# A change to a kernel

A Trainium2 kernel in Tile for eight cores. Each change is traced through the code before it is run; then its result is given, and at the end why.

## The inputs

From the reference program:

~~~python
kernel_name = 'mk_conv_preact_d2_conv_nchw512_8a238e'
~~~

The reference program's inputs, by name, type and shape, before any split over the cores:

~~~text
x: bfloat16 [8, 512, 32, 32]
L0_conv_cv1_w: bfloat16 [512, 512, 1, 1]
L0_conv_cv1_bn: bfloat16 [4, 512]
L0_conv_cv2_w: bfloat16 [512, 1024, 1, 1]
L0_conv_cv2_bn: bfloat16 [4, 512]
L0_conv_m_cv1_w: bfloat16 [2, 256, 256, 3, 3]
L0_conv_m_cv1_bn: bfloat16 [2, 4, 256]
L0_conv_m_qkv_w: bfloat16 [2, 768, 256, 1, 1]
L0_conv_m_rw: bfloat16 [2, 1, 4, 64, 1, 32]
L0_conv_m_rh: bfloat16 [2, 1, 4, 64, 32, 1]
L0_conv_m_cv2_w: bfloat16 [2, 256, 256, 1, 1]
L0_conv_m_cv2_bn: bfloat16 [2, 4, 256]
L1_conv_conv: bfloat16 [512, 512, 1, 1]
L1_conv_S: bfloat16 [512, 16]
L1_conv_T: bfloat16 [512, 16]
~~~

## The kernel

This version passes the check below. Parts that the changes do not touch are left out, as marked.

~~~python
import functools
from contextlib import ExitStack
from concourse import mybir
from concourse.libnrt import (
    PhysicalAddress,
    get_dma_mask_from_physical,
    logical_to_physical_core_id,
)
BF = mybir.dt.bfloat16
F32 = mybir.dt.float32
ALU = mybir.AluOpType
ACTF = mybir.ActivationFunctionType
AX = mybir.AxisListType
ET = mybir.EngineType
ALL = [list(range(8))]
LIMIT = 60.0
QK2 = (LIMIT * 8.0) ** 2
PIECES = [(0, c, c + 256) for c in range(0, 1024, 256)] + [(m, c, c + 512) for m in (1, 2, 3) for c in (0, 512)]
ICR = [(0, 12), (12, 12), (24, 8)]
def input_shard_spec():
    return {
        "x": (("core_a", "core_b", "hbm"), None, None, None),
        "L0_conv_m_cv1_w": ("hbm", "core_a", "core_b", None, None),
        "L0_conv_m_qkv_w": ("hbm", "core_a", "core_b", None, None),
        "L0_conv_m_cv2_w": ("hbm", "core_a", "core_b", None, None),
        "L0_conv_cv2_w": (None, ("core_a", "core_b", "hbm"), None, None),
        "L1_conv_conv": (None, ("core_a", "core_b"), None, None),
        "L1_conv_S": (("core_a", "core_b"), None),
    }
@functools.cache
def _to_rank0(node_id_4):
    phys = [logical_to_physical_core_id(lg, node_id_4, trn_type="TRN2") for lg in range(128)]
    plan = {}
    for lg, ps in enumerate(phys):
        r = lg % 8
        pd = phys[lg - r]
        plan[ps] = (r, pd, get_dma_mask_from_physical(ps, pd) if r else 0)
    return tuple(plan[p] for p in range(128))
def kernel(tc, ins, outs):
    with tc.sbuf_pool(name="flag", bufs=1) as flag:
        safe = flag.tile([1, 1], mybir.dt.int32, name="all_safe")
        with ExitStack() as es:
            _Kernel(tc, ins, outs[0], es, safe).run()
        ok = tc.nc.values_load(safe[:], min_val=0, max_val=1)
        with tc.If(ok == 0):
            with ExitStack() as es:
                _Kernel(tc, ins, outs[0], es, None).run()
class _Kernel:
    def __init__(self, tc, ins, out, es, all_safe):
        self.all_safe = all_safe
        self.with_max = all_safe is None
        self.tc, self.nc, self.ins, self.out, self.es = tc, tc.nc, ins, out, es
        nc = self.nc
        self.pe, self.act, self.dve, self.pool, self.sp = nc.tensor, nc.scalar, nc.vector, nc.gpsimd, nc.sync
        tag = "_max" if self.with_max else ""
        self.stream = "with_max" if self.with_max else None
        self.cst = es.enter_context(tc.sbuf_pool(name="cst" + tag, bufs=1))
        self.ovp = es.enter_context(tc.sbuf_pool(name="ovp" + tag, bufs=1))
        self.ov_at = 0
        self.wrk = es.enter_context(tc.sbuf_pool(name="wrk" + tag, bufs=2))
        self.psS = es.enter_context(tc.psum_pool(name="psS" + tag, bufs=2))
        self.psA = es.enter_context(tc.psum_pool(name="psA" + tag, bufs=1))
        self.psM = es.enter_context(tc.psum_pool(name="psM" + tag, bufs=2))
    def ct(self, shape, dt, name, tag=None):
        return self.cst.tile(shape, dt, name=name, tag=tag or name)
    def ov(self, shape, dt, name):
        t = self.ovp.tile(shape, dt, name=name, offset=self.ov_at)
        n = mybir.dt.size(dt)
        for d in shape[1:]:
            n *= d
        self.ov_at += (n + 31) // 32 * 32
        return t
    def wt(self, shape, dt, name, **k):
        return self.wrk.tile(shape, dt, name=name, tag=k.pop("tag", name), **k)
    def loads(self):
        ct, ins, sp, act = self.ct, self.ins, self.sp, self.act
        self.x = [ct([128, 1024], BF, f"x{c}") for c in range(4)]
        xin = ins["x"][0].rearrange("(c p) h w -> c p (h w)", p=128)
        self.bnr = self.ov([64, 128], BF, "bnr")
        self.w1n = self.ov([128, 4, 512], BF, "w1n")
        self.mw1n = self.ov([128, 1152], BF, "mw1n")
        self.qkvn = self.ov([128, 3, 128], BF, "qkvn")
        self.mw2n = self.ov([128, 128], BF, "mw2n")
        self.w2n = self.ov([128, 4, 128], BF, "w2n")
        self.wLn = self.ov([128, 4, 128], BF, "wLn")
        self.rwt = ct([128, 2, 2, 32], BF, "rwt")
        self.rht = ct([128, 2, 2, 32], BF, "rht")
        self.stt = self.ov([128, 5, 16], BF, "stt")
        pool = self.pool
        def ld(c):
            sp.dma_start(out=self.x[c][:], in_=xin[c])
        ld(0)
        sp.dma_start(out=self.mw1n[:], in_=ins["L0_conv_m_cv1_w"][0].rearrange("p i a b -> p (i a b)"))
        for c in (3, 1, 2):
            ld(c)
        sp.dma_start(out=self.bnr[0:16], in_=ins["L0_conv_cv1_bn"].rearrange("a (t p) -> (a t) p", p=128))
        sp.dma_start(out=self.bnr[16:32], in_=ins["L0_conv_cv2_bn"].rearrange("a (t p) -> (a t) p", p=128))
        sp.dma_start(out=self.bnr[32:48], in_=ins["L0_conv_m_cv1_bn"].rearrange("n a (t p) -> (n a t) p", p=128))
        sp.dma_start(out=self.bnr[48:64], in_=ins["L0_conv_m_cv2_bn"].rearrange("n a (t p) -> (n a t) p", p=128))
        sp.dma_start(out=self.w1n[:], in_=ins["L0_conv_cv1_w"].rearrange("(t p) i a b -> p t (i a b)", p=128))
    def late_loads(self):
        ins, sp = self.ins, self.sp
        self.dve.memset(self.qkvn[:, :, 0:1], 0.0)
        sp.dma_start(out=self.qkvn[:], in_=ins["L0_conv_m_qkv_w"][0].rearrange("(t p) i a b -> p t (i a b)", p=128))
        sp.dma_start(out=self.mw2n[:], in_=ins["L0_conv_m_cv2_w"][0].rearrange("p i a b -> p (i a b)"))
        sp.dma_start(out=self.stt[:, 0], in_=ins["L1_conv_S"][:, :])
        sp.dma_start(out=self.stt[:, 1:5], in_=ins["L1_conv_T"].rearrange("(t p) g -> p t g", p=128))
        for n in range(2):
            sp.dma_start(out=self.rwt[:, n], in_=ins["L0_conv_m_rw"][n, 0].rearrange("h d a f -> (h d) (a f)").rearrange("(t p) f -> p t f", p=128))
            sp.dma_start(out=self.rht[:, n], in_=ins["L0_conv_m_rh"][n, 0].rearrange("h d f a -> (h d) (f a)").rearrange("(t p) f -> p t f", p=128))
        sp.dma_start(out=self.w2n[:], in_=ins["L0_conv_cv2_w"].rearrange("(t p) i a b -> p t (i a b)", p=128))
        sp.dma_start(out=self.wLn[:], in_=ins["L1_conv_conv"].rearrange("(t p) i a b -> p t (i a b)", p=128))
    def constants(self):
        ct, pool, dve = self.ct, self.pool, self.dve
        self.identf = ct([128, 128], F32, "identf")
        self.ident = ct([128, 128], BF, "ident")
        pool.memset(self.identf[:], 1.0)
        pool.affine_select(out=self.identf[:], in_=self.identf[:], pattern=[[-1, 128]], base=0,
                           channel_multiplier=1, compare_op=ALU.is_equal, fill=0.0)
        pool.tensor_copy(self.ident[:], self.identf[:])
        self.gavg = ct([128, 128], F32, "gavg")
        pool.memset(self.gavg[:], 1.0 / 16.0)
        gv = self.gavg[:].rearrange("p (g s) -> p g s", s=16)
        pool.affine_select(out=gv, in_=gv, pattern=[[-16, 8], [0, 16]], base=0, channel_multiplier=1,
                           compare_op=ALU.is_ge, fill=0.0)
        pool.affine_select(out=gv, in_=gv, pattern=[[16, 8], [0, 16]], base=15, channel_multiplier=-1,
                           compare_op=ALU.is_ge, fill=0.0)
        self.onesf = ct([128, 128], F32, "onesf")
        pool.memset(self.onesf[:], 1.0)
        self.gavg2 = ct([128, 128], F32, "gavg2")
        pool.tensor_scalar(self.gavg2[:], self.gavg[:], 1.0 / 1024.0, None, op0=ALU.mult)
        self.onesb = ct([128, 128], BF, "onesb")
        pool.memset(self.onesb[:], 1.0)
        self.heads = ct([128, 2], BF, "heads")
        pool.memset(self.heads[:], 0.0)
        pool.memset(self.heads[0:64, 0:1], 1.0)
        pool.memset(self.heads[64:128, 1:2], 1.0)
        self.nrm = ct([128, 2, 2, 2, 2], F32, "nrm")
        self.myok = ct([128, 4], F32, "myok")
        pool.memset(self.myok[:], 1.0)
        self.warm = ct([128, 512], BF, "warm")
        self.dve.memset(self.warm[:], 0.0)
    def constants2(self):
        ct, pool = self.ct, self.pool
        self.yp = [[ct([128, 34, 34], BF, f"yp{n}{k}") for k in range(2)] for n in range(3)]
        for n in range(3):
            for k in range(2):
                self.border(self.yp[n][k])
        self.v = ct([128, 8, 4, 65], BF, "v")
        pool.memset(self.v[:, :, :, 64:65], 1.0)
        self.iota = self.ov([128, 512], F32, "l_iota")
        pool.iota(self.iota[:], pattern=[[1, 512]], base=0, channel_multiplier=0, allow_small_or_imprecise_dtypes=True)
        self.own = ct([128, 4], F32, "l_own")
        pool.iota(self.own[:], pattern=[[128, 4]], base=0, channel_multiplier=1, allow_small_or_imprecise_dtypes=True)
    def border(self, y):
        self.pool.memset(y[:, 0:34:33, :], 0.0)
        self.pool.memset(y[:, 1:33, 0:34:33], 0.0)
    def warm_up(self, n):
        ps = self.psA.tile([128, 512], F32, name="pwu", tag="a1")
        for _ in range(n):
            self.pe.matmul(ps[:], lhsT=self.warm[:, 0:128], rhs=self.warm[:], start=True, stop=True)
    def rel_pos(self, n):
        self.rsum = self.ct([128, 2, 1024], BF, f"rsum{n}", tag="rsum")
        self.dve.memset(self.rsum[:, :, 0:1], 0.0)
        for p in range(2):
            self.pool.tensor_tensor(self.rsum[:, p].rearrange("q (a b) -> q a b", b=32),
                                    self.rht[:, n, p, :].unsqueeze(2).to_broadcast([128, 32, 32]),
                                    self.rwt[:, n, p, :].unsqueeze(1).to_broadcast([128, 32, 32]), op=ALU.add)
    def bn_prep(self):
        ct, pe, dve, act, pool = self.ct, self.pe, self.dve, self.act, self.pool
        bnT = self.psA.tile([128, 64], BF, name="bnT", tag="a1")
        pe.transpose(bnT[:], self.bnr[:], self.ident[0:64, 0:64])
        bn = ct([128, 64], F32, "bn")
        act.copy(bn[:], bnT[:])
        yield
        self.bns = ct([128, 16], F32, "bns")
        self.bnb = ct([128, 16], F32, "bnb")
        self.hs = ct([128, 16], F32, "hs")
        self.hb = ct([128, 16], F32, "hb")
        var = ct([128, 16], F32, "bnv")
        bns, bnb = self.bns, self.bnb
        a = bn[:, 0:32].rearrange("p (s a t) -> p s a t", s=2, a=4)
        b = bn[:, 32:64].rearrange("p (s a t) -> p s a t", s=4, a=4)
        def v4(t):
            return t[:, 0:8].rearrange("p (s t) -> p s t", s=2), t[:, 8:16].rearrange("p (s t) -> p s t", s=4)
        va, vb = v4(var)
        pool.tensor_scalar(va, a[:, :, 3], 0.001, None, op0=ALU.add)
        pool.tensor_scalar(vb, b[:, :, 3], 0.001, None, op0=ALU.add)
        act.activation(var[:], var[:], ACTF.Sqrt)
        yield
        dve.reciprocal(var[:], var[:])
        for src, (vv, ss, bb) in ((a, [v4(t)[0] for t in (var, bns, bnb)]), (b, [v4(t)[1] for t in (var, bns, bnb)])):
            pool.tensor_tensor(ss, src[:, :, 0], vv, op=ALU.mult)
            pool.tensor_tensor(bb, src[:, :, 2], ss, op=ALU.mult)
            pool.tensor_tensor(bb, src[:, :, 1], bb, op=ALU.subtract)
        pool.tensor_scalar(self.hs[:], bns[:], 0.5, None, op0=ALU.mult)
        pool.tensor_scalar(self.hb[:], bnb[:], 0.5, None, op0=ALU.mult)
    def gn_coef(self, mom, k, name):
        dve, wt = self.dve, self.wt
        gp = self.psA.tile([128, k, 2], F32, name=f"gp{name}", tag="a0")
        self.pe.matmul(gp[:].rearrange("p a b -> p (a b)"), lhsT=self.gavg[:], rhs=mom[:].rearrange("p a b -> p (a b)"),
                       start=True, stop=True)
        return self.gn_tail(gp, k, name)
    def gn_tail(self, g, k, name):
        dve, wt = self.dve, self.wt
        v = wt([128, k], F32, f"v{name}")
        self.act.activation(v[:], g[:, :, 0], ACTF.Square)
        dve.tensor_sub(v[:], g[:, :, 1], v[:])
        dve.tensor_scalar(v[:], v[:], 0.0, 1e-5, op0=ALU.max, op1=ALU.add)
        rstd = wt([128, k], F32, f"rs{name}")
        self.act.activation(v[:], v[:], ACTF.Sqrt)
        dve.reciprocal(rstd[:], v[:])
        nb = wt([128, k], F32, f"nb{name}")
        dve.scalar_tensor_tensor(nb[:], g[:, :, 0], -1.0, rstd[:], op0=ALU.mult, op1=ALU.mult)
        return rstd, nb
    def gn1(self):
        dve, act, wt = self.dve, self.act, self.wt
        mv = wt([128, 4, 2], F32, "mv1")
        scr = wt([128, 1024], BF, "scr1", tag="hh", bufs=4)
        sq = wt([128, 2], F32, "sq1")
        dum = wt([128, 1], F32, "dum")
        act.activation(dum[:], self.warm[:, 0:1], ACTF.Sqrt)
        self.warm_up(7)
        def stats(c):
            st = wt([128, 2, 6], F32, f"st{c}")
            for h in range(2):
                dve.bn_stats(st[:, h], self.x[c][:, h * 512:(h + 1) * 512])
            dve.bn_aggr(mv[:, c], st[:].rearrange("p a b -> p (a b)"))
        stats(0)
        src = self.mw1n[:].rearrange("p (i k) -> p i k", k=9)
        dst = self.sh1[:].rearrange("p (k o) -> p k o", o=128)
        for k0, k1 in ((0, 4), (4, 9)):
            self.transposes([src[:, :, k] for k in range(k0, k1)], dst[:, k0:k1], [dve])
        self.share(0, self.g1, self.sh1)
        bnp = self.bn_prep()
        act.activation(scr[:], self.x[3][:], ACTF.Square, accum_out=sq[:, 1:2])
        next(bnp)
        act.activation(scr[:], self.x[3][:], ACTF.Identity, accum_out=sq[:, 0:1])
        stats(1)
        next(bnp)
        stats(2)
        m2 = wt([128, 3], F32, "m21")
        dve.tensor_mul(m2[:], mv[:, 0:3, 0], mv[:, 0:3, 0])
        dve.tensor_scalar_mul(mv[:, 3], sq[:], 1.0 / 1024.0)
        dve.tensor_add(mv[:, 0:3, 1], mv[:, 0:3, 1], m2[:])
        for _ in bnp:
            pass
        self.late_loads()
        w1b = [self.w1n[:, ot, it * 128:(it + 1) * 128] for it in range(4) for ot in range(4)]
        w1T = self.w1T[:].rearrange("p a b o -> p (a b) o")
        self.warm_up(4)
        self.transposes(w1b[:8], w1T[:, 0:8], [dve])
        rs, nb = self.gn_coef(mv, 4, "n1")
        self.transposes(w1b[8:], w1T[:, 8:16], [act])
        act.activation(dum[:], self.onesf[:, 0:1], ACTF.Silu)
        self.xn = [self.ct([128, 1024], BF, f"xn{c}") for c in range(4)]
        def norm(e, c, h):
            sl = slice(h * 512, (h + 1) * 512)
            e.tensor_scalar(self.xn[c][:, sl], self.x[c][:, sl], rs[:, c:c + 1], nb[:, c:c + 1], op0=ALU.mult, op1=ALU.add)
        norm(self.pool, 2, 1)
        for c in range(4):
            norm(dve, c, 0)
        for c in (0, 1, 3):
            norm(dve, c, 1)
    def transposes(self, blocks, dst, engs, tags=None):
        for n, s in enumerate(range(0, len(blocks), 8)):
            b = blocks[s:s + 8]
            if tags:
                pt = self.psA.tile([128, 8, 128], BF, name="pt", tag=tags[n % len(tags)])
            else:
                pt = self.psM.tile([128, 8, 128], BF, name="pt", tag="m")
            for k, ap in enumerate(b):
                self.pe.transpose(pt[:, k], ap, self.ident[:])
            e = engs[n % len(engs)]
            (self.act.copy if e is self.act else e.tensor_copy)(dst[:, s:s + len(b)], pt[:, 0:len(b)])
    def share(self, k, dst, src):
        cc = self.cc
        inc = cc.remote_dma_broadcast_einops(dst[:], src[:], remote_sem=cc.sems[k], repeat="R p f -> S p R f")
        cc.wait_inc(cc.sems[k], inc, acquire=[dst[:]])
    def l1_prep(self):
        ct, dve, act, pe, wt = self.ct, self.dve, self.act, self.pe, self.wt
        iota, own = self.iota, self.own
        stt = self.stt
        mx = ct([128, 5], F32, "l_mx")
        dve.tensor_reduce(mx[:], stt[:], axis=AX.X, op=ALU.max)
        e = ct([128, 5, 16], F32, "l_e")
        dve.tensor_tensor(e[:], stt[:], mx[:].unsqueeze(2).to_broadcast([128, 5, 16]), op=ALU.subtract)
        act.activation(e[:], e[:], ACTF.Exp)
        yield
        sm = ct([128, 5], F32, "l_sm")
        em = ct([128, 5], F32, "l_em")
        dve.tensor_reduce(sm[:], e[:], axis=AX.X, op=ALU.add)
        dve.tensor_reduce(em[:], e[:], axis=AX.X, op=ALU.max)
        gain = ct([128, 5], F32, "l_gain")
        dve.reciprocal(gain[:], sm[:])
        dve.tensor_mul(gain[:], gain[:], em[:])
        eq = ct([128, 5, 16], F32, "l_eq")
        dve.tensor_tensor(eq[:], e[:], em[:].unsqueeze(2).to_broadcast([128, 5, 16]), op=ALU.is_equal)
        dve.scalar_tensor_tensor(eq[:], eq[:], -1024.0, iota[:, 0:16].unsqueeze(1).to_broadcast([128, 5, 16]),
                                 op0=ALU.mult, op1=ALU.add)
        idx = ct([128, 5], F32, "l_idx")
        dve.tensor_reduce(idx[:], eq[:], axis=AX.X, op=ALU.min)
        dve.tensor_scalar_add(idx[:], idx[:], 1024.0)
        def row_bcast(cols, nt, dt, idm, on, name):
            dg = wt([128, 4, 128], dt, "dg", bufs=1)
            for t in range(nt):
                dve.tensor_scalar_mul(dg[:, t], idm[:], cols[:, t:t + 1])
            yield
            ps = self.psA.tile([128, nt * 128], F32, name="prow", tag="a0" if name == "t" else "a1")
            for t in range(nt):
                pe.matmul(ps[:, t * 128:(t + 1) * 128], lhsT=on[:], rhs=dg[:, t], start=True, stop=True)
            r = self.ov([128, nt * 128], F32, f"l_row{name}")
            dve.tensor_copy(r[:], ps[:])
            return r
        srow = yield from row_bcast(idx[:, 0:1], 1, F32, self.identf, self.onesf, "s")
        trow = yield from row_bcast(idx[:, 1:5], 4, F32, self.identf, self.onesf, "t")
        dve.scalar_tensor_tensor(trow[:], trow[:], 512.0, iota[:], op0=ALU.mult, op1=ALU.add)
        key = ct([128, 4], F32, "l_key")
        dve.scalar_tensor_tensor(key[:], idx[:, 1:5], 512.0, own[:], op0=ALU.mult, op1=ALU.add)
        rk = ct([128, 4], F32, "l_rk")
        for t in range(4):
            scr = wt([128, 512], F32, "l_scr", tag="th", bufs=4)
            dve.tensor_scalar(scr[:], trow[:], key[:, t:t + 1], 0.0, op0=ALU.is_lt, op1=ALU.add, accum_out=rk[:, t:t + 1])
            yield
        rrow = yield from row_bcast(rk, 4, F32, self.identf, self.onesf, "r")
        rr = ct([128, 4], F32, "l_rr")
        for t in range(4):
            scr = wt([128, 512], F32, "l_scr2", tag="hh", bufs=4)
            dve.scalar_tensor_tensor(scr[:], iota[:], rk[:, t:t + 1], rrow[:], op0=ALU.is_equal, op1=ALU.mult,
                                     accum_out=rr[:, t:t + 1])
            yield
        wm = self.ov([128, 4, 128], BF, "l_wm")
        pm = self.ov([128, 4, 512], BF, "l_pm")
        for t in range(4):
            dve.scalar_tensor_tensor(wm[:, t], srow[:], idx[:, 1 + t:2 + t], self.wLn[:, t], op0=ALU.is_equal, op1=ALU.mult)
            dve.tensor_scalar(pm[:, t], iota[:], rr[:, t:t + 1], gain[:, 1 + t:2 + t], op0=ALU.is_equal, op1=ALU.mult)
            yield
        ps = self.psM.tile([128, 512], F32, name="pwl", tag="m")
        for t in range(4):
            pe.matmul(ps[:], lhsT=wm[:, t], rhs=pm[:, t], start=(t == 0), stop=(t == 3))
        dve.tensor_scalar_mul(self.sh3[:, 512:1024], ps[:], gain[:, 0:1])
        self.share(2, self.g3, self.sh3)
    def mw1(self, n, it, k, mt):
        return self.g1[:, mt * 4 + it * 2 + n, k * 128:(k + 1) * 128]
    def qkv(self, n, it, ot):
        return self.g2[:, (ot // 3) * 4 + it * 2 + n, (ot % 3) * 128:(ot % 3 + 1) * 128]
    def mw2(self, n, it, mt):
        return self.g2[:, mt * 4 + it * 2 + n, 384:512]
    def w2(self, it, mt):
        return self.g3[:, it, mt * 128:(mt + 1) * 128]
    def wL(self, it, mt):
        return self.g3[:, 2 * it, 512 + mt * 128:512 + (mt + 1) * 128]
    def silu_steps(self, ps, w, si, done, lag=(1, 1)):
        th = self.wt([128, 512], F32, "th", bufs=4)
        hh = self.wt([128, 512], F32, "hh", bufs=4)
        self.dve.tensor_scalar(hh[:, 0:w], ps, self.hs[:, si:si + 1], self.hb[:, si:si + 1], op0=ALU.mult, op1=ALU.add)
        for _ in range(lag[0]):
            yield
        self.act.activation(th[:, 0:w], hh[:, 0:w], ACTF.Tanh)
        for _ in range(lag[1]):
            yield
        done(th[:, 0:w], hh[:, 0:w])
    def silu(self, dst, ps, si):
        self.act.activation(dst, ps, ACTF.Silu, bias=self.bnb[:, si:si + 1], scale=self.bns[:, si:si + 1])
    def cv1(self, ot, h):
        ps = self.psM.tile([128, 512], F32, name="pc1", tag="m")
        for it in range(4):
            self.pe.matmul(ps[:], lhsT=self.w1T[:, it, ot], rhs=self.xn[it][:, h * 512:(h + 1) * 512],
                           start=(it == 0), stop=(it == 3))
        if ot >= 2:
            self.silu(self.yp[0][ot - 2][:, 1 + 16 * h:17 + 16 * h, 1:33], ps[:].rearrange("p (a b) -> p a b", b=32), ot)
        else:
            self.silu(self.t1[ot][:, h * 512:(h + 1) * 512], ps[:], ot)
    def conv(self, n, mt, r0, nr, tanh, lag=(1, 1)):
        y = self.yp[n]
        box = {}
        def mm(it, k):
            if "ps" not in box:
                box["ps"] = self.psM.tile([128, 512], F32, name="pcv", tag="m")
            ps = box["ps"][:, 0:nr * 32]
            dy, dx = k // 3, k % 3
            self.pe.matmul(ps, lhsT=self.mw1(n, it, k, mt), rhs=y[it][:, r0 + dy:r0 + dy + nr, dx:dx + 32],
                           start=(it == 0 and k == 0), stop=(it == 1 and k == 8))
            if it == 1 and k == 8:
                dst = self.z[n][mt][:, r0 * 32:(r0 + nr) * 32]
                if not tanh:
                    return self.silu(dst, ps, 8 + 2 * n + mt)
                return self.silu_steps(ps, nr * 32, 8 + 2 * n + mt, lambda th, hh: self.dve.scalar_tensor_tensor(
                    dst, th, 1.0, hh, op0=ALU.add, op1=ALU.mult), lag=lag)
        return [(nr * 32 / 1950, functools.partial(mm, it, k)) for it in range(2) for k in range(9)]
    def qk(self, n, p, h, which=(0, 1)):
        sl = slice(h * 512, (h + 1) * 512)
        for wh in which:
            ps = self.psM.tile([128, 512], F32, name="pqk", tag="m")
            for it in range(2):
                self.pe.matmul(ps[:], lhsT=self.qkv(n, it, 2 * wh + p), rhs=self.z[n][it][:, sl],
                               start=(it == 0), stop=(it == 1))
            if wh == 0:
                self.dve.tensor_copy(self.q[:, p, sl], ps[:])
            else:
                self.dve.tensor_add(self.k[:, p, sl], ps[:], self.rsum[:, p, sl])
    def vv(self, n, jp):
        ps = self.psM.tile([128, 2, 4, 64], F32, name="pv", tag="m")
        for jj in range(2):
            jt = 2 * jp + jj
            for half in range(2):
                for it in range(2):
                    self.pe.matmul(ps[:, jj, 2 * half:2 * half + 2].rearrange("p a b -> p (a b)"),
                                   lhsT=self.z[n][it][:, jt * 128:(jt + 1) * 128], rhs=self.qkv(n, it, 4 + half),
                                   start=(it == 0), stop=(it == 1))
        self.dve.tensor_copy(self.v[:, 2 * jp:2 * jp + 2, :, 0:64], ps[:])
    def cv2_rhs(self, it, c):
        r0, nr = ICR[c]
        if it < 2:
            return self.t1[it][:, r0 * 32:(r0 + nr) * 32]
        return self.yp[(it - 2) // 2][it % 2][:, 1 + r0:1 + r0 + nr, 1:33]
    def cv2_mm(self, ps, mt, it, c):
        self.pe.matmul(ps, lhsT=self.w2(it, mt), rhs=self.cv2_rhs(it, c), start=(it == 0), stop=(it == 7))
    def cv2(self, mt, c):
        box = {}
        w = ICR[c][1] * 32
        def mm(it):
            if it == 0:
                box["ps"] = self.psM.tile([128, 512], F32, name="pc2", tag="m")
            self.cv2_mm(box["ps"][:, 0:w], mt, it, c)
            if it == 7:
                return self.cv2_steps(box["ps"][:, 0:w], mt, c)
        return [(w / 1950, functools.partial(mm, it)) for it in range(8)]
    def cv2_part(self, mt, c):
        box = {}
        w = ICR[c][1] * 32
        sl = slice(ICR[c][0] * 32, ICR[c][0] * 32 + w)
        def mm(it):
            if it == 0:
                box["ps"] = self.psM.tile([128, 512], F32, name="pc2", tag="m")
            self.pe.matmul(box["ps"][:, 0:w], lhsT=self.w2(it, mt), rhs=self.cv2_rhs(it, c), start=(it == 0), stop=(it == 5))
            if it == 5:
                self.part[mt] = self.wt([128, 384], BF, f"part{mt}", bufs=1)
                self.dve.tensor_copy(self.part[mt][:, 0:w], box["ps"][:, 0:w])
        return [(w / 1950, functools.partial(mm, it)) for it in range(6)]
    def cv2_steps(self, ps, mt, c):
        def done(th, hh):
            sv = self.wt([128, 384], F32, "sv", bufs=4)
            self.dve.scalar_tensor_tensor(sv[:, 0:ps.shape[-1]], th, 1.0, hh, op0=ALU.add, op1=ALU.mult)
            self.x1_sum(mt, c, sv)
        yield from self.silu_steps(ps, ps.shape[-1], 4 + mt, done, lag=(3, 2))
        yield
        yield
        self.x1_sq(mt, c)
    def x1_sum(self, mt, c, sv):
        r0, nr = ICR[c]
        sl = slice(r0 * 32, (r0 + nr) * 32)
        self.dve.scalar_tensor_tensor(self.x1[mt][:, sl], sv[:, 0:nr * 32], 1.0, self.x[mt][:, sl], op0=ALU.mult,
                                      op1=ALU.add, accum_out=self.sums[:, mt, 0, c:c + 1])
    def x1_sq(self, mt, c, dve=False):
        r0, nr = ICR[c]
        x1 = self.x1[mt][:, r0 * 32:(r0 + nr) * 32]
        scr = self.wt([128, 384], BF, "sqd" if dve else "sqs", bufs=1)
        acc = self.sums[:, mt, 1, c:c + 1]
        if dve:
            self.dve.scalar_tensor_tensor(scr[:, 0:nr * 32], x1, 1.0, x1, op0=ALU.mult, op1=ALU.mult, accum_out=acc)
        else:
            self.act.activation(scr[:, 0:nr * 32], x1, ACTF.Square, accum_out=acc)
    def norms_sq(self, n):
        if n == 0:
            ts = [self.ct([128, 2, 1024], BF, f"sq{i}", tag=f"x1{2 + i}") for i in range(2)]
            self.sq = [[t[:, p] for p in range(2)] for t in ts]
        else:
            t = self.ct([128, 2, 1024], BF, "sq2", tag="x13")
            self.sq = [[self.ct([128, 1024], BF, f"sq3{p}", tag=f"z0{p}")[:] for p in range(2)], [t[:, p] for p in range(2)]]
        for i, t in enumerate((self.q, self.k)):
            for p in range(2):
                self.pool.tensor_tensor(self.sq[i][p], t[:, p], t[:, p], op=ALU.mult)
    def norms(self, n):
        ps = self.psM.tile([128, 2, 2, 2, 8], F32, name="pn", tag="m")
        for i in range(2):
            for p in range(2):
                for b in range(8):
                    self.pe.matmul(ps[:, i, p, :, b], lhsT=self.sq[i][p][:, b * 128:(b + 1) * 128], rhs=self.heads[:],
                                   start=True, stop=True)
        self.dve.tensor_reduce(self.nrm[:, n], ps[:], axis=AX.X, op=ALU.max)
    def x1_alloc(self, ms):
        for m in ms:
            self.x1[m] = self.ct([128, 1024], F32, f"x1{m}")
    def check_bound(self):
        pe, dve, ct = self.pe, self.dve, self.ct
        ps = self.psM.tile([16, 128], F32, name="pnt", tag="m")
        pe.transpose(ps[:], self.nrm[:].rearrange("p n i a b -> p (n i a b)"), self.identf[:])
        m1 = ct([16, 1], F32, "nm1")
        dve.tensor_reduce(m1[:], ps[:], axis=AX.X, op=ALU.max)
        yield
        ps = self.psM.tile([1, 16], F32, name="pnu", tag="m")
        pe.transpose(ps[:], m1[:], self.identf[0:16, 0:16])
# ... lines 494 to 500 left out
        self.share(3, self.oks, self.myok)
        yield
    def all_ok(self):
        t = self.ct([1, 1], F32, "nall")
        self.dve.tensor_reduce(t[:], self.oks[0:1, :, 0], axis=AX.X, op=ALU.min)
        self.dve.tensor_copy(self.all_safe[:], t[:])
    def rows_with_max(self, c, p):
# ... lines 508 to 511 left out
        for ib in range(nr // 4):
            i0 = r0 * 32 + ib * 128
            for e in range(2):
                hd = slice(e * 64, (e + 1) * 64)
                ps = self.psS.tile([128, 2, 512], F32, name="pss", tag="s")
# ... lines 517 to 522 left out
                a = wt([128, 8, 128], BF, "am")
                act.activation(a[:].rearrange("p a b -> p (a b)"), ps[:].rearrange("p a b -> p (a b)"), ACTF.Exp,
                               scale=0.125, bias=mx[:])
                pt = self.psM.tile([128, 8, 128], BF, name="pt", tag="m")
# ... lines 527 to 530 left out
                po = self.psA.tile([128, 65], F32, name="pav", tag="a0")
# ... lines 532 to 536 left out
    def attention_with_max(self, n, side, fills):
# ... lines 538 to 544 left out
        for _ in side:
            pass
        self.drain(fills[1][2])
        for c in range(3):
# ... lines 549 to 555 left out
    def advance(self):
        for t in list(self.tasks):
            if next(t, self) is self:
                self.tasks.remove(t)
    def spend(self, fill, us):
        while fill and us > 0:
            c, f = fill.pop(0)
            g = f()
            us -= c
            if g is not None and next(g, self) is not self:
                self.tasks.append(g)
        return us
    def drain(self, fill, gap=1.0):
        while fill or self.tasks:
            self.advance()
            self.spend(fill, gap)
    def attention(self, n, pre, fills):
# ... lines 573 to 578 left out
        def S(s):
            c, p, jt = steps[s]
            r0, nr = ICR[c]
            w = nr * 32
            ps = self.psS.tile([128, 2, 512], F32, name="pss", tag="s")
            for e in range(2):
                pe.matmul(ps[:, e, 0:w], lhsT=k[e * 64:(e + 1) * 64, p, jt * 128:(jt + 1) * 128],
                          rhs=q[e * 64:(e + 1) * 64, p, r0 * 32:r0 * 32 + w], start=True, stop=True)
            a = self.wt([128, 2, 384], BF, "a", bufs=8)
            act.activation(a[:, :, 0:w], ps[:, :, 0:w], ACTF.Exp, scale=0.125)
            a_of[s] = a
        def AV(s):
            c, p, jt = steps[s]
            nb = ICR[c][1] // 4
            if jt == 0:
                acc[0] = [self.psA.tile([128, 512], F32, name="pav", tag=f"a{l}") for l in range(2)]
            a = a_of.pop(s)
            for ib in range(nb):
                for e in range(2):
                    c0 = (ib * 2 + e) * 65
                    for l in range(2):
                        pe.matmul(acc[0][l][:, c0:c0 + 65], lhsT=a[l * 64:(l + 1) * 64, e, ib * 128:(ib + 1) * 128],
                                  rhs=v[l * 64:(l + 1) * 64, jt, 2 * p + e, :], start=(jt == 0 and c0 == 0), stop=(jt == 7),
                                  skip_group_check=True)
            if jt == 7:
                if p == 0:
                    self.ao[c] = self.wt([128, 3, 256], BF, "ao")
                t = norm(c, p, nb, acc[0])
                next(t)
                if s == len(steps) - 1:
                    for _ in t:
                        pass
                else:
                    self.tasks.append(t)
        def norm(c, p, nb, pav):
            w = nb * 130
            sm = self.wt([128, 390], F32, "av1")
            dve.tensor_copy(sm[:, 0:w], pav[0][:, 0:w])
            dve.tensor_add(sm[:, 0:w], sm[:, 0:w], pav[1][:, 0:w])
            yield
            s3 = sm[:, 0:w].rearrange("p (a b) -> p a b", b=65)
            rc = self.wt([128, 6, 1], F32, "rc")
            dve.reciprocal(rc[:, 0:2 * nb], s3[:, :, 64:65])
            yield
            dve.tensor_mul(self.ao[c][:, 0:nb, p * 128:(p + 1) * 128].rearrange("p a (e d) -> p a e d", d=64),
                           s3[:, :, 0:64].rearrange("p (a e) d -> p a e d", e=2),
                           rc[:, 0:2 * nb].rearrange("p (a e) o -> p a e o", e=2).to_broadcast([128, nb, 2, 64]))
        N = len(steps)
        def ahead(s):
            for f in pre.get(s, []):
                g = f()
                if g is not None:
                    self.tasks.append(g)
        order = [0, 1, 2, 3, 8, 9, 10, 11, 4, 5, 6, 7] + list(range(12, N))
        credit, av, held = {}, 0, False
        ahead(0)
        S(order[0])
        for s in range(N):
# ... lines 637 to 640 left out
            for _ in range(2):
                if av < N and av in order[:s]:
                    if av % 8 == 0 and av and not held:
                        hold = held = True
                        break
# ... lines 646 to 649 left out
            for i, (a, b, fill) in enumerate(fills):
                if a <= s <= b and fill:
                    credit[i] = credit.get(i, 0.0) + sum(c for c, _ in fill) / (b - s + 1) if s < b else 1e9
                    if credit[i] > 0.7 or hold or s == b:
                        credit[i] = self.spend(fill, max(credit[i], 0.3))
        while av < N:
            AV(av)
            av += 1
    def epi(self, n, c, lag=(2, 2)):
# ... lines 659 to 661 left out
        for p in range(2):
            pt = self.psM.tile([128, 384], BF, name="pat", tag="m")
            for ib in range(nb):
                self.pe.transpose(pt[:, ib * 128:(ib + 1) * 128], self.ao[c][:, ib, p * 128:(p + 1) * 128], self.ident[:])
            self.dve.tensor_copy(aoT[:, p, 0:w], pt[:, 0:w])
            yield
        pend = []
        def finish(mt):
            def done(th, hh):
                zs = self.wt([128, 384], BF, "zs")
                self.dve.scalar_tensor_tensor(zs[:, 0:w], th, 1.0, hh, op0=ALU.add, op1=ALU.mult)
                self.dve.tensor_add(self.yp[n + 1][mt][:, 1 + r0:1 + r0 + nr, 1:33], self.yp[n][mt][:, 1 + r0:1 + r0 + nr, 1:33],
                                    zs[:, 0:w].rearrange("p (a b) -> p a b", b=32))
            return done
        for mt in range(2):
            ps = self.psM.tile([128, 512], F32, name="pm2", tag="m")
            for p in range(2):
                self.pe.matmul(ps[:, 0:w], lhsT=self.mw2(n, p, mt), rhs=aoT[:, p, 0:w], start=(p == 0), stop=(p == 1))
            for g in list(pend):
                if next(g, self) is self:
                    pend.remove(g)
            pend.append(self.silu_steps(ps[:, 0:w], w, 12 + 2 * n + mt, finish(mt), lag=lag))
            next(pend[-1])
            yield
        while pend:
            for g in list(pend):
                if next(g, self) is self:
                    pend.remove(g)
            yield
    def run(self):
        tc = self.tc
        ct = self.ct
        self.g1 = self.ov([128, 8, 1152], BF, "g1")
        self.g2 = ct([128, 8, 512], BF, "g2")
        self.g3 = ct([128, 8, 1024], BF, "g3")
        self.sh1 = self.ov([128, 1152], BF, "sh1")
        self.sh2 = self.ov([128, 512], BF, "sh2")
        self.sh3 = self.ov([128, 1024], BF, "sh3")
        self.loads()
        self.oks = ct([128, 8, 4], F32, "oks")
        with tc.collective(replica_groups=ALL, stream=self.stream, shared_outs=[self.g1[:], self.g2[:], self.g3[:], self.oks[:]], sems=4) as cc:
            self.cc = cc
            with tc.manual_schedule(engines={ET.PE, ET.Activation, ET.DVE}):
                self.compute()
            if not self.with_max:
                self.all_ok()
        self.gather()
    def compute(self):
        ct, pe, act, dve = self.ct, self.pe, self.act, self.dve
        P = functools.partial
        self.tasks, self.part = [], {}
        self.w1T = self.ov([128, 4, 4, 128], BF, "w1T")
        self.t1 = [ct([128, 1024], BF, f"t1{k}") for k in range(2)]
        self.z = [[ct([128, 1024], BF, f"z{n}{k}") for k in range(2)] for n in range(2)]
        self.q = self.ov([128, 2, 1024], BF, "q")
        self.k = self.ov([128, 2, 1024], BF, "k")
        self.x1 = {}
        self.x1_alloc((0, 1))
        self.sums = ct([128, 4, 2, 3], F32, "sums")
        self.constants()
        self.gn1()
        self.constants2()
        for h in range(2):
            for ot in (2, 3):
                self.cv1(ot, h)
        side = self.l1_prep()
        first = [f for mt in range(2) for _, f in self.conv(0, mt, 0, 16, tanh=False)]
        for i, f in enumerate(first):
            f()
            if i == 2:
                self.transposes([self.qkvn[:, t] for t in range(3)] + [self.mw2n[:]],
                                self.sh2[:].rearrange("p (k o) -> p k o", o=128), [dve], tags=["a0"])
                self.share(1, self.g2, self.sh2)
                self.rel_pos(0)
            if i == 8:
                self.transposes([self.w2n[:, t] for t in range(4)], self.sh3[:, 0:512].rearrange("p (k o) -> p k o", o=128),
                                [dve], tags=["a1"])
            if i in (4, 8) or i > 10 and i % 4 == 3:
                next(side, None)
        second = self.conv(0, 0, 16, 16, True) + self.conv(0, 1, 16, 16, True)
        def rest(side):
            more = 1
            while more:
                more = next(side, 0) != 0
                yield
                yield
                yield
        def pre_of(n, fill, fill2):
            sp2 = lambda us: P(lambda: self.spend(fill2, us) and None)
            sp = lambda us: P(lambda: self.spend(fill, us) and None)
            return {0: [sp(1.0), P(self.qk, n, 0, 0, (0,)), sp(0.5), P(self.qk, n, 0, 0, (1,)), sp(1.0), P(self.vv, n, 0), sp(0.5)],
                    1: [P(self.qk, n, 1, 0, (0,))], 2: [P(self.qk, n, 1, 0, (1,))], 3: [P(self.vv, n, 1)],
                    7: [sp2(1.0)], 8: [self.advance, sp2(1.0), P(self.qk, n, 0, 1, (1,))], 9: [P(self.vv, n, 2)],
                    10: [P(self.qk, n, 1, 1, (1,))], 11: [P(self.vv, n, 3)],
                    14: [P(self.qk, n, 0, 1, (0,))], 16: [P(self.qk, n, 1, 1, (0,))],
                    20: [P(self.epi, n, 0)], 35: [P(self.epi, n, 1)]}
        def conv(n, r0, nr, lag=(1, 1)):
            return self.conv(n, 0, r0, nr, True, lag) + self.conv(n, 1, r0, nr, True, lag)
        fill2 = self.cv1_fill()
        pre = pre_of(0, second, fill2)
        pre[6] = [P(rest, side)]
        pre[17] = [P(self.norms_sq, 0)]
        c20, c21 = conv(1, 0, 11, (3, 2)), conv(1, 11, 12)
        fills = [(0, 5, second), (9, 27, fill2), (29, 43, c20), (44, 47, c21[:10])]
        if self.with_max:
            self.attention_with_max(0, side, fills[:3])
        else:
            self.attention(0, pre, fills)
            c21 = c21[10:]
        self.spend(c21, 0.5)
        if not self.with_max:
            self.norms(0)
        self.finish_attention(0, c21)
        self.drain(c21)
        self.x1_alloc((2, 3) if self.with_max else (2,))
        self.rel_pos(1)
        second = conv(1, 23, 9)
        fill2 = [u for mt in range(4) for u in self.cv2_part(mt, 1)]
# ... lines 780 to 785 left out
        if self.with_max:
            self.attention_with_max(1, [], fills)
        else:
            self.attention(1, pre, fills)
        self.end_phase()
        ng = self.sums.shape[-1]
        gp = self.psM.tile([128, 4, 2], F32, name="gp2", tag="m")
        for c in range(ng):
            pe.matmul(gp[:], lhsT=self.gavg2[:], rhs=self.sums[:, :, :, c], start=(c == 0), stop=(c == ng - 1))
        self.warm_up(7)
        rs, nb = self.gn_tail(gp, 4, "n2")
        x1n = [ct([128, 1024], BF, f"x1n{c}", tag=f"xn{c}") for c in range(4)]
        x1 = self.x1
        def x1norm(c, c0, c1, on=None):
            src, dst = x1[c][:, c0:c1], x1n[c][:, c0:c1]
            if c == 2 or on is act:
                act.activation(dst, src, ACTF.Identity, scale=rs[:, c:c + 1], bias=nb[:, c:c + 1])
            else:
                (self.pool if c == 3 else dve).tensor_scalar(dst, src, rs[:, c:c + 1], nb[:, c:c + 1], op0=ALU.mult, op1=ALU.add)
        for c0, c1 in ((0, 256), (256, 512)):
            for c in range(4):
# ... lines 807 to 811 left out
        def bank(pool, tag):
            return pool.tile([128, 512], F32, name="pl", tag=tag)[:]
        halves = [(0, 512), (512, 1024)]
        for mt in range(4):
            if mt == 0:
                banks = [bank(self.psA, "a0"), bank(self.psM, "m"), bank(self.psM, "m")]
                parts = [(0, 256), (256, 512), (512, 1024)]
            elif mt < 3:
                t = self.psS.tile([128, 2, 512], F32, name="pl", tag="s")
                banks, parts = [t[:, 0], t[:, 1]], halves
            else:
                banks, parts = [bank(self.psA, "a1"), bank(self.psA, "a0")], halves
            for n, (ps, (c0, c1)) in enumerate(zip(banks, parts)):
                if mt == 0 and n == 1:
                    dve.tensor_add(self.fin[0][:, 0:256], banks[0][:, 0:256], x1[0][:, 0:256])
                    x1norm(0, 512, 1024)
                elif mt == 0 and n == 2:
                    dve.tensor_add(self.fin[0][:, 256:512], banks[1][:, 0:256], x1[0][:, 256:512])
                for it in range(4):
# ... lines 831 to 835 left out
    def end_phase(self):
# ... lines 837 to 841 left out
        dum = self.wt([128, 1], F32, "dum")
        act.activation(dum[:], self.bnb[:, 0:1], ACTF.Silu)
        late, pss = [], []
        for mt in range(4):
            if mt % 2 == 0:
                t = self.psS.tile([128, 2, 512], F32, name="pc4", tag="s")
            pss.append(t[:, mt % 2, 0:w])
            late += [functools.partial(self.cv2_mm, pss[mt], mt, it, 2) for it in range(6)]
        svs = {}
        def run(k):
            for f in late[:k]:
                f()
            del late[:k]
        def fin_mm(mt):
            ps = self.psM.tile([128, 512], F32, name="pc3", tag="m")
            pe.matmul(ps[:, 0:w1], lhsT=self.ident[:], rhs=self.part[mt][:, 0:w1], start=True, stop=False)
            for it in (6, 7):
                pe.matmul(ps[:, 0:w1], lhsT=self.w2(it, mt), rhs=self.cv2_rhs(it, 1), start=False, stop=(it == 7))
            svs[mt] = self.wt([128, 384], F32, "sv", bufs=4)
            self.silu(svs[mt][:, 0:w1], ps[:, 0:w1], 4 + mt)
        aoT = self.wt([128, 2, 384], BF, "aoT")
        def tr(p):
            pt = self.psA.tile([128, 384], BF, name="pat", tag=f"a{p}")
            for ib in range(nr // 4):
                pe.transpose(pt[:, ib * 128:(ib + 1) * 128], self.ao[c][:, ib, p * 128:(p + 1) * 128], self.ident[:])
            dve.tensor_copy(aoT[:, p, 0:w], pt[:, 0:w])
# ... lines 868 to 875 left out
        for mt in range(2):
            ps = self.psA.tile([128, 512], F32, name="pm2", tag=f"a{mt}")
# ... lines 878 to 901 left out
        for mt in range(4):
            sv.append(self.wt([128, 512], F32, "th", bufs=4))
            self.silu(sv[mt][:, 0:w], pss[mt], 4 + mt)
        self.warm_up(8)
        for mt in range(4):
            self.x1_sum(mt, 2, sv[mt])
        self.x1_sq(0, 2)
        self.x1_sq(1, 2)
        act.activation(dum[:], self.onesf[:, 0:1], ACTF.Sqrt)
        self.x1_sq(2, 2, dve=True)
        self.x1_sq(3, 2, dve=True)
    def finish_attention(self, n, fill):
        self.spend(fill, 1.5)
        self.tasks.append(self.epi(n, 2, (1, 1)))
        self.drain(fill, 0.5)
    def cv1_fill(self):
        out = []
        for ot in range(2):
            for h in range(2):
                box = {}
                def mm(it, ot=ot, h=h, box=box):
                    sl = slice(h * 512, (h + 1) * 512)
                    if it == 0:
                        box["ps"] = self.psM.tile([128, 512], F32, name="pc1", tag="m")
                    self.pe.matmul(box["ps"][:], lhsT=self.w1T[:, it, ot], rhs=self.xn[it][:, sl], start=(it == 0), stop=(it == 3))
                    if it == 3:
                        return self.silu_steps(box["ps"][:], 512, ot, lambda th, hh: self.dve.scalar_tensor_tensor(
                            self.t1[ot][:, sl], th, 1.0, hh, op0=ALU.add, op1=ALU.mult), lag=(3, 2))
                out += [(0.263, functools.partial(mm, it)) for it in range(4)]
        return out
    def gather(self):
        tc, sp, act, fin = self.tc, self.sp, self.act, self.fin
        recv = self.ovp.tile([128, 4, 7, 1024], BF, name="recv", offset=0)
        ov = self.out.rearrange("b (m p) h w -> m p b (h w)", p=128)
        same = _to_rank0(0) == _to_rank0(1)
        with tc.collective(replica_groups=ALL, stream=self.stream, shared_outs=[recv[:]], sems=len(PIECES)) as cc:
            for arm in tc.SwitchCoreId([ET.Pool, ET.SP, ET.Activation], n=128 if same else 512):
                par = arm.node_id_4 & 1
                rank, pd, mask = _to_rank0(par)[arm.pa.phys]
                pa = PhysicalAddress.from_phys(pd)
                if rank == 0:
                    cc.wait_entry_barrier(synchronizes=[recv[:]])
                    def own(m, c0, c1):
                        sp.dma_start(out=ov[m, :, 0, c0:c1], in_=fin[m][:, c0:c1])
                    for c0, c1 in ((0, 256), (256, 512), (512, 1024)):
                        own(0, c0, c1)
                    n_inc = sum(_to_rank0(par)[logical_to_physical_core_id(arm.logical % 128 + s, par, trn_type="TRN2")][2].bit_count()
                                for s in range(1, 8))
                    for i, (m, c0, c1) in enumerate(PIECES):
                        cc.wait_inc(cc.sems[i], n_inc, acquire=[recv[:, m, :, c0:c1]])
                        (sp if i % 2 else act).dma_start(out=ov[m, :, 1:8, c0:c1], in_=recv[:, m, :, c0:c1])
                        if i in (3, 5, 7):
                            own((i - 1) // 2, 0, 1024)
                else:
                    for i, (m, c0, c1) in enumerate(PIECES):
                        cc.remote_dma(recv[:, m, rank - 1, c0:c1], fin[m][:, c0:c1], remote_sem=cc.sems[i], pid=pa.pnc,
                                      routing_id=pa.rid, dma_engine_mask=mask)
~~~

## The check

Each version is built for the chip and then run in the instruction-level simulator with its race detector on. The run must end, and the outputs must be finite and agree with the reference within bounds. A version can fail by a data race, a semaphore race, a deadlock, NaN or inf, wrong values, a read of memory that it has not written, or a refusal by the build. The simulator fills memory that was never written with NaN and refuses most reads of bytes that still belong to an earlier tile. Tile gives a tile its slot at its first write; tiles of one tag take their slots in the order in which the code first writes them, while other ready work may be reordered; a deadlock over slots is found when the kernel is built.

## Change 1, to the kernel above

~~~diff
--- before.py
+++ after.py
@@ -99,12 +99,15 @@
         sp.dma_start(out=self.bnr[48:64], in_=ins["L0_conv_m_cv2_bn"].rearrange("n a (t p) -> (n a t) p", p=128))
         sp.dma_start(out=self.w1n[:], in_=ins["L0_conv_cv1_w"].rearrange("(t p) i a b -> p t (i a b)", p=128))
     def late_loads(self):
-        ins, sp = self.ins, self.sp
-        self.dve.memset(self.qkvn[:, :, 0:1], 0.0)
+        ins, sp, dve = self.ins, self.sp, self.dve
+        dve.memset(self.qkvn[:, :, 0:1], 0.0)
         sp.dma_start(out=self.qkvn[:], in_=ins["L0_conv_m_qkv_w"][0].rearrange("(t p) i a b -> p t (i a b)", p=128))
         sp.dma_start(out=self.mw2n[:], in_=ins["L0_conv_m_cv2_w"][0].rearrange("p i a b -> p (i a b)"))
         sp.dma_start(out=self.stt[:, 0], in_=ins["L1_conv_S"][:, :])
         sp.dma_start(out=self.stt[:, 1:5], in_=ins["L1_conv_T"].rearrange("(t p) g -> p t g", p=128))
+        yield
+        for t in (self.rwt[:, :, :, 0:1], self.rht[:, :, :, 0:1], self.w2n[:, :, 0:1], self.wLn[:, :, 0:1]):
+            dve.memset(t, 0.0)
         for n in range(2):
             sp.dma_start(out=self.rwt[:, n], in_=ins["L0_conv_m_rw"][n, 0].rearrange("h d a f -> (h d) (a f)").rearrange("(t p) f -> p t f", p=128))
             sp.dma_start(out=self.rht[:, n], in_=ins["L0_conv_m_rh"][n, 0].rearrange("h d f a -> (h d) (f a)").rearrange("(t p) f -> p t f", p=128))
@@ -234,8 +237,8 @@
         self.share(0, self.g1, self.sh1)
         bnp = self.bn_prep()
         act.activation(scr[:], self.x[3][:], ACTF.Square, accum_out=sq[:, 1:2])
+        act.activation(scr[:], self.x[3][:], ACTF.Identity, accum_out=sq[:, 0:1])
         next(bnp)
-        act.activation(scr[:], self.x[3][:], ACTF.Identity, accum_out=sq[:, 0:1])
         stats(1)
         next(bnp)
         stats(2)
@@ -245,13 +248,15 @@
         dve.tensor_add(mv[:, 0:3, 1], mv[:, 0:3, 1], m2[:])
         for _ in bnp:
             pass
-        self.late_loads()
+        late = self.late_loads()
+        next(late)
         w1b = [self.w1n[:, ot, it * 128:(it + 1) * 128] for it in range(4) for ot in range(4)]
         w1T = self.w1T[:].rearrange("p a b o -> p (a b) o")
         self.warm_up(4)
         self.transposes(w1b[:8], w1T[:, 0:8], [dve])
         rs, nb = self.gn_coef(mv, 4, "n1")
         self.transposes(w1b[8:], w1T[:, 8:16], [act])
+        self.warm_up(6)
         act.activation(dum[:], self.onesf[:, 0:1], ACTF.Silu)
         self.xn = [self.ct([128, 1024], BF, f"xn{c}") for c in range(4)]
         def norm(e, c, h):
@@ -262,6 +267,8 @@
             norm(dve, c, 0)
         for c in (0, 1, 3):
             norm(dve, c, 1)
+        for _ in late:
+            pass
     def transposes(self, blocks, dst, engs, tags=None):
         for n, s in enumerate(range(0, len(blocks), 8)):
             b = blocks[s:s + 8]
@@ -306,7 +313,7 @@
             for t in range(nt):
                 dve.tensor_scalar_mul(dg[:, t], idm[:], cols[:, t:t + 1])
             yield
-            ps = self.psA.tile([128, nt * 128], F32, name="prow", tag="a0" if name == "t" else "a1")
+            ps = self.psM.tile([128, nt * 128], F32, name="prow", tag="m")
             for t in range(nt):
                 pe.matmul(ps[:, t * 128:(t + 1) * 128], lhsT=on[:], rhs=dg[:, t], start=True, stop=True)
             r = self.ov([128, nt * 128], F32, f"l_row{name}")
@@ -721,8 +728,8 @@
         self.constants()
         self.gn1()
         self.constants2()
-        for h in range(2):
-            for ot in (2, 3):
+        for ot in (2, 3):
+            for h in range(2):
                 self.cv1(ot, h)
         side = self.l1_prep()
         first = [f for mt in range(2) for _, f in self.conv(0, mt, 0, 16, tanh=False)]
@@ -736,7 +743,7 @@
             if i == 8:
                 self.transposes([self.w2n[:, t] for t in range(4)], self.sh3[:, 0:512].rearrange("p (k o) -> p k o", o=128),
                                 [dve], tags=["a1"])
-            if i in (4, 8) or i > 10 and i % 4 == 3:
+            if i in (4, 8) or i > 18 and i % 4 == 3:
                 next(side, None)
         second = self.conv(0, 0, 16, 16, True) + self.conv(0, 1, 16, 16, True)
         def rest(side):
~~~

### Trace

1. Hunks in order.
 - `late_loads` becomes a generator with one `yield`. Four DVE memsets touch column 0 of `rwt`, `rht`, `w2n` and `wLn` before their SP DMAs.
 - `gn1` swaps the ACT Identity pass over `scr` with the first `next(bnp)`.
 - `gn1` drives `late` in two parts and adds `warm_up(6)` on `psA` tag `a1`.
 - `prow` moves from `psA` `a0`/`a1` to `psM` tag `m`.
 - The `cv1` loops swap nesting.
 - `next(side)` now runs at i = 4, 8, 19, 23, 27, 31, 35 instead of 4, 8, 11, 15, 19, 23, 27, 31, 35.

2. Is the generator run to its end? `next(late)` runs the `qkvn` memset and the DMAs of `qkvn`, `mw2n` and `stt`, and stops at `yield`. After the norms, `for _ in late: pass` issues the four memsets, four DMAs of `rwt`/`rht` (n = 0, 1), and those of `w2n` and `wLn`. All this is still inside `gn1`, ahead of every reader, among them `rel_pos(0)` at i = 2, the `w2n` transposes at i = 8, and `wLn` in the `wm` step. The only call is the one changed, so nothing is left unissued.

3. Do the memsets leave zeros in place of weights? `self.rwt[:, :, :, 0:1]` is [128, 2, 2, 1]. The DMAs write `rwt[:, n]` for n = 0 and 1, so the column is covered. `w2n[:]` and `wLn[:]` are written whole. Memset and DMA touch the same tile, so Tile records the write-after-write and the DMA waits. These are bf16 SBUF writes on VectorE, and all names exist: `dve` is unpacked in the new first line. The bytes end as loaded.

4. Can SP waiting on DVE close a cycle? The late DMAs wait for memsets placed after the DVE norms. Those norms need `x`, the `gp` matmul and `bn` work, and by engine order the transposes before them, whose loads (`x`, `mw1n`, `bnr`, `w1n`) are issued by `loads()` and need no memset. Pool's `rel_pos(0)` waits for `rwt`/`rht`; its DVE memset of `rsum` does not wait on Pool's add. No norm depends on `rel_pos`, so the chain runs one way.

5. The ACT swap. Square writes `scr` with `accum_out=sq[:, 1:2]`, then Identity rewrites `scr` with `sq[:, 0:1]`, then `act.copy(bn[:], bnT[:])`. `scr` is never read. PE's transpose into `bnT` (`a1`) follows `warm_up(7)` in PE order; the copy waits for it and releases `a1`. The second `next(bnp)` issues Sqrt on ACT after Pool's adds, whose input `bn` is already copied. `sq` is complete before DVE scales it into `mv[:, 3]`. The arithmetic is unchanged.

6. `warm_up(6)` takes `a1`, which has one slot. Earlier holders are the `warm_up(7)` tile, which nobody reads, `bnT`, released by the ACT copy earlier in program order, and the `warm_up(4)` tile, which nobody reads. The next holder is the `w2n` transpose at i = 8. `gp` uses `a0`. `warm` is zeroed by DVE in `constants`. Each matmul has `start=True, stop=True` over 512 fp32, one bank, so nothing accumulates there.

7. The `cv1` order is now (2,0), (2,1), (3,0), (3,1). (2,1) needs all four second halves of `xn`, including Pool's `norm(self.pool, 2, 1)`; those are issued in `gn1`, before the matmuls. Each `pc1` is evacuated by `silu` at once. All of `yp[0]` is written before the first conv, which with `r0=0, nr=16` reads rows 0 to 17. The order of two independent indices carries no dependence.

8. Side steps by hand. Yields of `l1_prep`: 1 after Exp; 2 after `dg` of "s"; 3 after `prow` "s" and `dg` of "t"; 4 after `prow` "t" and rank t = 0; 5 to 7 ranks; 8 `dg` of "r"; 9 `prow` "r" and `rr` t = 0; 10 to 12 `rr`; 13 to 16 `wm`/`pm`; then the end. The loop takes 7 steps (the old one took 9), so step 9's `prow` now falls inside attention. There `pav` holds both `a0` and `a1` across jt 0..7, which is what the move to `m` sidesteps.

9. Does `m`, with two slots, deadlock in the first loop? At i = 18 `pcv` of mt 1 opens. At i = 19, after that matmul, `prow` "s" needs the other slot, that of `pcv` mt 0. That tile's reader is the ACT `silu` issued at i = 17, which waits on finished matmuls, `bns` and `bnb`. PE stalls and continues. `dve.tensor_copy(r[:], ps[:])` frees `prow` straight away. At i = 23 `prow` "t" takes the slot so freed; its 512 fp32 are one bank, four single matmuls on disjoint columns. One open chain plus one transient tile fit.

10. The same in attention. `second` is forced to its end at s = 5 by `1e9`. `sp2(1.0)` pops 4 units of 0.263: after three, 0.211 remains, so the fourth closes its `pc1` chain. Thus at most one chain from `fill2` or `c20` is open, and `qk`, `vv`, `pat`, `pm2` are each evacuated by DVE on the spot (`pm2` by `next(pend[-1])`). `prow` "r" behaves likewise: its `dg` is written one step earlier and its copy is issued with its matmul. At pre[0] the code already places `qk` and `vv` tiles beside an open `pcv`, so a chain plus a rotating tile is exactly that load. Some lines of `attention` are left out; the printed ones show no second open chain.

11. Tag `hh`, four slots: `l_scr2` of t = 0 now also falls in attention. `silu_steps` holds `hh` for about five advances with lag (3, 2), while chains of `fill2` close roughly every five trips of s = 9..27. Two or three are held at most around there, and `l_scr2` has no reader and frees itself. `l_scr` under `th` is now used wholly in the first loop, where the tanh path is off. No slot cycle appears.

12. Is share 2 late? `rest` starts at pre[6] and takes a step every three advances; ten calls need about 30 advances, short of the 48 trips, and `finish_attention` drains `tasks` anyway. `g3` is first read by `cv2_part`, built after that. Share order stays 0, 1, 2, 3. In the max path `for _ in side: pass` finishes it before the row loop; some lines before it are left out.

13. `ov` offsets: `l_rows`, `l_rowt`, `l_rowr`, `l_wm`, `l_pm` are taken in the same order with the same sizes, and no new SBUF tile appears. The footprint does not move.

14. Weighing. The riskiest new access is `prow` in `m` beside open conv chains; `dve.tensor_copy(r[:], ps[:])` directly after its matmuls closes it. No fault was found, so the forecast is that the check is met; the remaining doubt is slot timing in the lines left out.

Verdict before the run: it passes the check (chance of passing: 86 in 100).

### Result

The version passed the check.

## Why change 1 passed

A near version deadlocked:

~~~text
concourse.bass_interp.DeadlockException: Deadlock detected!
Tile prow_684 (needed by I-685, InstMatmult from kernel.py::318) is waiting for a slot of tag 'a1' of pool 'psA' (bufs=1); all of that tag's slots are held by pav_539.
If the tiles on a line above must be live at the same time, raise bufs= for their tag or give some of them another tag.
Core 0, ins I-686, InstMatmult from kernel.py::318 deadlocked waiting for instruction I-685, InstMatmult from kernel.py::318 to start in instruction I-686
Core 0, ins I-687, InstMatmult from kernel.py::318 deadlocked waiting for instruction I-685, InstMatmult from kernel.py::318 to start in instruction I-687
[cut]
~~~

From that version to this one:

~~~diff
--- before.py
+++ after.py
@@ -314,5 +314,5 @@
                 dve.tensor_scalar_mul(dg[:, t], idm[:], cols[:, t:t + 1])
             yield
-            ps = self.psA.tile([128, nt * 128], F32, name="prow", tag="a0" if name == "t" else "a1")
+            ps = self.psM.tile([128, nt * 128], F32, name="prow", tag="m")
             for t in range(nt):
                 pe.matmul(ps[:, t * 128:(t + 1) * 128], lhsT=on[:], rhs=dg[:, t], start=True, stop=True)
~~~

The place most open to breaking is the third `prow`, name "r". `l1_prep` writes it in its ninth `next(side, None)`. With `i > 18` the first loop makes only seven calls (i = 4, 8, 19, 23, 27, 31, 35); with `i > 10` it made nine, the last at i = 35, so in the earlier kernel "r" was done before any `pav` existed.

Now the ninth call comes from `rest` inside `attention`, where `acc[0]` holds `a0` and `a1` from `jt == 0` until `norm` has read them after `jt == 7`. The near version still gave "r" tag `a1`, and the message says so: `prow_684` waits for `a1`, held by `pav_539`. I-685 to I-687 are matmuls of one source line, which excludes "s" with its single matmul; "t" used `a0`. The later AV matmuls likely stood behind them in PE's fixed order; the message is cut before that edge.

`self.psM.tile(..., name="prow", tag="m")` removes the cycle. `m` has two slots, and `dve.tensor_copy(r[:], ps[:])` follows the matmuls and needs no later PE work.

The message gives the wait and its holder, and the rule follows from the code: under `manual_schedule`, a tile may not wait for a slot whose release needs work that lies behind it on the same engine. Chip: not run.

The trace in hindsight. The forecast was right. Step 8 decided it: it counted seven calls, put "r" on the ninth and saw that `pav` holds both tags of `psA`. The recount agrees: 36 entries in `first`, five hits above 18 plus i = 4 and 8, and nine calls under `i > 10`. Steps 9 and 10 gave the reason that `m` frees itself, the immediate DVE copy. One figure in step 11 is false: it has chains of `fill2` close roughly every five trips of s = 9..27, but the `sp2(1.0)` calls at pre[7] and pre[8] first take 8 of its 16 units, so only two chains are left for those 19 trips; the forecast does not turn on it. Steps 10 and 12 rested partly on left-out lines of `attention` and `attention_with_max`; the pass settles that two `m` slots suffice and that the `hh` count of step 11 raises no deadlock.

To carry over. When a generator is stepped fewer times before a phase, count its yields to find which PSUM tile now falls inside that phase, and check whether its tag is held there by an accumulator whose release needs work that comes later on the same engine in its `manual_schedule` order.
